# A change to a kernel

A Trainium2 kernel in raw Bass. Each change is traced through the code before it is run; then its result is given, and at the end why.

## The inputs

From the reference program:

~~~python
kernel_name = 'mk_macaron_d1_jaxref_r8_d968ab'
_drawn_inputs = setup_inputs
def setup_inputs(seed: int=0):
    np.random.seed(seed)
    _w = jnp.asarray
    def _L0_attn_setup():
        import jax, jax.numpy as jnp
        import numpy as np
        D_MODEL = 128
        N_HEADS = 4
        N_KV_HEADS = 2
        HEAD_DIM = D_MODEL // N_HEADS
        N_REP = N_HEADS // N_KV_HEADS
        EPS_RMS = 1e-06
        EPS_NORM = 1e-12
        def _rmsnorm(x, w):
            var = jnp.mean(jnp.square(x), axis=-1, keepdims=True)
            return x * jax.lax.rsqrt(var + EPS_RMS) * w
        def _l2norm(x):
            n = jnp.sqrt(jnp.sum(jnp.square(x), axis=-1, keepdims=True))
            return x / jnp.maximum(n, EPS_NORM)
        key = jax.random.key(seed)
        ks = jax.random.split(key, 8)
        B, L = (2, 512)
        s = 0.02
        return {'x': jax.random.normal(ks[0], (B, L, D_MODEL), dtype=jnp.float32), 'norm_w': jnp.ones((D_MODEL,), dtype=jnp.float32), 'Wq': jax.random.normal(ks[1], (D_MODEL, N_HEADS * HEAD_DIM), dtype=jnp.float32) * s, 'Wk': jax.random.normal(ks[2], (D_MODEL, N_KV_HEADS * HEAD_DIM), dtype=jnp.float32) * s, 'Wv': jax.random.normal(ks[3], (D_MODEL, N_KV_HEADS * HEAD_DIM), dtype=jnp.float32) * s, 'Wo': jax.random.normal(ks[4], (N_HEADS * HEAD_DIM, D_MODEL), dtype=jnp.float32) * s, 'gate': jnp.asarray(0.1, dtype=jnp.float32), 'log_temperature': jnp.asarray(np.log(10.0), dtype=jnp.float32)}
    _L0_attn_in = _L0_attn_setup()
    def _L0_ffn_setup():
        import jax, jax.numpy as jnp
        import numpy as np
        DIM = 128
        HIDDEN = 384
        SCALE = 1.0 / 127.0
        def _dequant(w_int, dtype):
            return w_int.astype(dtype) * jnp.asarray(SCALE, dtype)
        key = jax.random.key(seed)
        k_x, k_g, k_u, k_d = jax.random.split(key, 4)
        x = jax.random.normal(k_x, (4, 256, DIM), dtype=jnp.float32)
        w_gate = jax.random.randint(k_g, (HIDDEN, DIM), -127, 128, dtype=jnp.int32)
        w_up = jax.random.randint(k_u, (HIDDEN, DIM), -127, 128, dtype=jnp.int32)
        w_down = jax.random.randint(k_d, (DIM, HIDDEN), -127, 128, dtype=jnp.int32)
        return {'x': x, 'w_gate': w_gate, 'w_up': w_up, 'w_down': w_down}
    _L0_ffn_in = _L0_ffn_setup()
    _d = {'L0_attn_x': _L0_attn_in['x'], 'L0_attn_norm_w': _L0_attn_in['norm_w'], 'L0_attn_Wq': _L0_attn_in['Wq'], 'L0_attn_Wk': _L0_attn_in['Wk'], 'L0_attn_Wv': _L0_attn_in['Wv'], 'L0_attn_Wo': _L0_attn_in['Wo'], 'L0_attn_gate': _L0_attn_in['gate'], 'L0_attn_log_temperature': _L0_attn_in['log_temperature'], 'L0_ffn_w_gate': _L0_ffn_in['w_gate'], 'L0_ffn_w_up': _L0_ffn_in['w_up'], 'L0_ffn_w_down': _L0_ffn_in['w_down']}
    _x0 = _d['L0_attn_x']
    _d['L0_attn_x'] = jax.random.normal(jax.random.fold_in(jax.random.key(seed), 1), (8, 1024, 128), dtype=_x0.dtype)
    del _x0
    return _d
def setup_inputs(seed=0):
    import zlib
    import numpy as np
    out = dict(_drawn_inputs(seed))
    spreads = {'L0_attn_norm_w': (1.0, 0.6)}
    factors = {'L0_attn_Wq': 64.0, 'L0_attn_Wk': 64.0, 'L0_attn_Wv': 64.0, 'L0_attn_Wo': 64.0}
    for name, (base, spread) in spreads.items():
        noise = np.random.default_rng([zlib.crc32(name.encode()), seed]).standard_normal(out[name].shape)
        drawn = base * np.exp(spread * noise) if base else spread * noise
        out[name] = jnp.asarray(drawn.astype(out[name].dtype))
    for name, factor in factors.items():
        out[name] = (out[name] * factor).astype(out[name].dtype)
    return out
~~~

## The kernel

This version passes the check below. Parts that the changes do not touch are left out, as marked.

~~~python
import concourse.bass as bass
from concourse import mybir
from contextlib import ExitStack
dt = mybir.dt
ALU = mybir.AluOpType
ACT = mybir.ActivationFunctionType
AXX = mybir.AxisListType.X
def macaron_kernel(nc, x, norm_w, wq, wk, wv, wo, gate, log_temp, w_gate, w_up, w_down, out):
    f32, f16, bf16, i32 = dt.float32, dt.float16, dt.bfloat16, dt.int32
    P = 128
    B, L, D = x.shape
    HID = w_gate.shape[0]
    NJ = HID // P
    DQ, DK = wq.shape[1], wk.shape[1]
    HD = 32
    NH, NKV = DQ // HD, DK // HD
    NQK = NH + NKV
    TPC = 4
    CH = TPC * P
    NT = B * L // P
    NC = NT // TPC
    TPB = L // P
    QCS = L // CH
    LN_EPS, RMS_EPS, L2_MIN = 1e-5, 1e-6, 1e-12
    QSCALE = 64.0
    HOT = 32.0
# ... lines 27 to 30 left out
    with ctx:
        def sb(name, shape, d=f32):
            return ctx.enter_context(nc.sbuf_tensor(name, shape, d))
        def sem(name):
            return ctx.enter_context(nc.semaphore(name))
        X = sb("X", [P, NT, D])
        ident16 = sb("ident16", [P, P], f16)
        ident32 = sb("ident32", [P, P])
        causal = sb("causal", [P, P], bf16)
# ... lines 40 to 49 left out
        QKVO = sb("QKVO", [P, 2, DQ + 2 * DK + D], f16)
        NQKV = DQ + 2 * DK
# ... lines 52 to 59 left out
        hotflag = sb("hotflag", [1, 1], i32)
# ... lines 61 to 64 left out
        k_exp = sb("k_exp", [P, 1])
# ... lines 66 to 77 left out
        HL = [sb(f"HL{i}", [P, NJ, CH], f16) for i in range(2)]
        AMV = [sb(f"AMV{i}", [P, TPC, 2]) for i in range(2)]
        AN = [sb(f"AN{i}", [P, TPC, P]) for i in range(2)]
        AS = [sb(f"AS{i}", [P, 2, TPC, P], f16) for i in range(2)]
        rv = [sb(f"rv{i}", [P, TPC]) for i in range(2)]
        RMS = [sb(f"RMS{i}", [P, TPC]) for i in range(2)]
# ... lines 84 to 91 stand in the diff
        KT = [sb(f"KT{i}", [P, NKV, L], f16) for i in range(2)]
        V = [sb(f"V{i}", [P, TPB, NQKV]) for i in range(2)]
        PT = [sb(f"PT{i}", [P, NH, CH]) for i in range(2)]
        PVS = sb("PVS", [P, 2, CH])
        RD = sb("RD", [P, CH])
# ... lines 97 to 100 left out
        OH = sb("OH", [P, CH], f16)
        OL = sb("OL", [P, CH], f16)
        bank = [ctx.enter_context(nc.psum_tensor(f"bank{i}", [P, 2, CH], f32)) for i in range(4)]
        GU = bank[0:NJ]
        XP = bank[3][:, 0, :].bitcast(f16).rearrange("p (s n) -> p s n", s=2)
        DN = bank[3][:, 1, :].rearrange("p (t d) -> p t d", t=TPC)
# ... lines 107 to 112 stand in the diff
        (s_w, s_wo_in, s_one, s_wready, s_wprep, s_wt, s_wpe, s_kact, s_const) = [sem("s_" + n) for n in (
            "w", "wo_in", "one", "wready", "wprep", "wt", "wpe", "kact", "const")]
        (s_stat, s_rstd, s_xn, s_xh, s_xp, s_xt, s_gu, s_silu, s_h, s_hh, s_hl, s_dn,
         s_res, s_out) = [sem("s_" + n) for n in (
# ... lines 117 to 125 stand in the diff
                step(i, i)
            with eng.Fori(0, (n - head - tail) // 2) as it:
                for u in range(2):
# ... lines 129 to 131 left out
        def pipeline(eng, ops, early=(), after={}):
            lo, hi = min(o for o, _ in ops), max(o for o, _ in ops)
            first = 2 - lo
            first += (NC - hi - first) % 2
            def step(k, c):
                for off, op in ops:
                    if 0 <= k + off < NC and (op, k + off) not in early:
# ... lines 139 to 144 stand in the diff
            for i in range(NC - hi, NC - lo):
                step(i, i)
                if i in after:
                    after[i]()
# ... lines 149 to 155 left out
        def ffn_x_lo(e, k, c, ph, parity):
            if k % 2 != parity:
                return
            e.wait_ge(s_xh, c + NC * ph + 1)
            e.tensor_tensor(XS[k % 2][:, 1, :, :], XN[k % 2][:, :, :], XS[k % 2][:, 0, :, :],
                            ALU.subtract).then_inc(s_xl[k % 2], 2)
        def ffn_dve(e, ph, when, after={}):
            def stats(k, c):
                if ph == 0:
                    e.wait_ge(s_xin[k % 2], (c - k % 2) * 8 + 16)
                g = c + NC * ph
                if k >= 1 or ph:
                    e.wait_ge(s_stat, 2 * g)
                for t in range(TPC):
                    i = e.bn_stats(bns[:, t, :], tile(c, t))
                i.then_inc(s_stat, 1)
            def sums_there(k, c):
                e.wait_ge(s_stat, 2 * (c + NC * ph) + 1)
# ... lines 174 to 177 left out
            def normalise(k, c):
# ... lines 179 to 186 left out
            def hidden(k, c, j):
                n = (c + NC * ph) * NJ + j
                e.wait_ge(s_silu, n + 1)
                if k >= 1 or ph:
                    e.wait_ge(s_hh, n - NJ + 1)
                    e.wait_ge(s_hl, n - NJ + 1)
                e.scalar_tensor_tensor(H[j][:, :], SG[j][:, :], k_isilu[:, 0:1], GU[j][:, 1, :],
                                       ALU.mult, ALU.mult).then_inc(s_h, 1)
            def residual(k, c):
                e.wait_ge(s_dn, c + NC * ph + 1)
                e.scalar_tensor_tensor(tiles(c), DN, k_ffn[:, 0:1], tiles(c),
                                       ALU.mult, ALU.add).then_inc(s_res, 1)
            def x_lo(k, c):
                ffn_x_lo(e, k, c, ph, 1)
            stages = (stats, sums_there, aggregate)
            if ph:
                early = [[(op, c) for c in range(2) for op in stages] + [(normalise, 0)] +
                         [(op, 2) for op in stages] + [(normalise, 1)]]
            else:
                early = [[(op, 0) for op in stages] + [(normalise, 0)], [(op, 1) for op in stages]]
# ... lines 207 to 210 left out
            early = sum(early, [])
# ... lines 212 to 216 left out
        def ffn_pool(e, ph, when, after={}):
            def rstd(k, c):
                g = c + NC * ph
                e.wait_ge(s_stat, 2 * g + 2)
                if k >= 2 or ph:
                    e.wait_ge(s_xn, g - 1)
                e.tensor_tensor(RS[k % 2][:, :], MV[k % 2][:, :, 1], eps_ln[:, :], ALU.add)\
                    .then_inc(s_rstd, 1)
                e.wait_ge(s_rstd, 2 * g + 1)
                e.tensor_tensor(RS[k % 2][:, :], RS[k % 2][:, :], nhalf[:, 0:TPC], ALU.pow)\
                    .then_inc(s_rstd, 1)
            def h_lo(k, c, j):
                n = (c + NC * ph) * NJ + j
                e.wait_ge(s_hh, n + 1)
                e.tensor_tensor(HL[k % 2][:, j, :], H[j][:, :], HH[k % 2][:, j, :],
                                ALU.subtract).then_inc(s_hl, 1)
            def x_lo(k, c):
                ffn_x_lo(e, k, c, ph, 0)
            early = [(rstd, 0), (rstd, 1), (x_lo, 0)] if ph else [(rstd, 0), (x_lo, 0), (rstd, 1)]
            if when == 0:
                for op, c in early:
                    op(c, c)
                return
            pipeline(e, [(3, rstd), (2, x_lo)] +
                     [(0, lambda k, c, j=j: h_lo(k, c, j)) for j in range(NJ)], early, after)
        def ffn_act(e, ph, when, after={}):
            def x_hi(k, c):
                g = c + NC * ph
                e.wait_ge(s_xn, g + 1)
                if k >= 2 or ph:
                    e.wait_ge(s_xp, g - 1)
                e.activation(XS[k % 2][:, 0, :, :], XN[k % 2][:, :, :], ACT.Copy).then_inc(s_xh, 1)
            def xt_out(k, c):
                e.wait_ge(s_xp, c + NC * ph + 1)
                e.activation(XT[k % 2][:, :, :], XP, ACT.Copy).then_inc(s_xt, 1)
            def silu(k, c, j):
                n = (c + NC * ph) * NJ + j
                e.wait_ge(s_gu, n + 1)
                if k >= 1 or ph:
                    e.wait_ge(s_h, n - NJ + 1)
                e.activation(SG[j][:, :], GU[j][:, 0, :], ACT.Silu, scale=k_silu[:, 0:1])\
                    .then_inc(s_silu, 1)
            def h_hi(k, c, j):
                n = (c + NC * ph) * NJ + j
                e.wait_ge(s_h, n + 1)
                if j == 0 and (k >= 2 or ph):
# ... lines 263 to 269 stand in the diff
                return
            def op(f, j):
                return lambda k, c: f(k, c, j)
# ... lines 273 to 279 stand in the diff
                if k >= 1 or ph:
                    e.wait_ge(s_xt, g)
                for part in range(2):
                    for t in range(TPC):
                        i = e.transpose(XP[:, part, t * P:(t + 1) * P], XS[k % 2][:, part, t, :],
                                        ident16[:, :])
                i.then_inc(s_xp, 1)
            def gate_up(k, c, j):
                n = (c + NC * ph) * NJ + j
                if j == 0:
                    e.wait_ge(s_xt, c + NC * ph + 1)
                if k >= 1 or ph:
                    e.wait_ge(s_h, n - NJ + 1)
                for w in range(2):
                    passes = [(0, 0), (0, 1)] + [(1, 0)] * low
                    for a, (wp, xp) in enumerate(passes):
                        i = e.matmul(GU[j][:, w, :], WT[:, wp, w * NJ + j, :], XT[k % 2][:, xp, :],
                                     start=a == 0, stop=a == len(passes) - 1)
                i.then_inc(s_gu, 1)
            def down(k, c):
                g = c + NC * ph
                e.wait_ge(s_hl, (g + 1) * NJ)
                if k >= 1 or ph:
                    e.wait_ge(s_res, g)
                for t in range(TPC):
                    passes = [(hp, wp, j) for hp, wp in [(0, 0), (1, 0)] + [(0, 1)] * low
                              for j in range(NJ)]
                    for a, (hp, wp, j) in enumerate(passes):
                        i = e.matmul(DN[:, t, :],
                                     (HH, HL)[hp][k % 2][:, j, t * P:(t + 1) * P],
                                     WT[:, wp, 2 * NJ + j, :], start=a == 0,
                                     stop=a == len(passes) - 1)
                i.then_inc(s_dn, 1)
            early = [(x_t, 0)]
            if when == 0:
                x_t(0, 0)
# ... lines 316 to 322 stand in the diff
        USES = {0: [("x", 0), ("x", 1)], 1: [("qkv", 0, 0), ("qkv", 0, 1)],
                2: [("qkv", 1, 0), ("qkv", 1, 1)], 3: [("wo", 1)],
                7: [("t", 0, 0), ("t", 0, 1)], 8: [("t", 0, 2), ("wo", 0)],
                10: [("t", 1, 0), ("t", 1, 1)], 11: [("t", 1, 2)]}
        MOVED = {0: [], 1: [], 2: USES[0], 3: USES[1], 4: USES[2]}
# ... lines 328 to 333 stand in the diff
        def bank_uses(shift):
            def planned(us):
                return [v for u in us
                        for v in [u] + (row_uses(u[1]) if shift and u[0] == "t" and u[2] == 2 else [])]
# ... lines 338 to 351 left out
            PER = {a_cp: sum(u[0] == "qkv" for u in in_batch),
                   a_free: sum(u[0] != "qkv" for u in in_batch), a_full: len(in_batch)}
            def at_batch(s, k, b, v):
                return v if k is None or isinstance(b, int) else v + (b - k) * PER[s]
# ... lines 356 to 362 stand in the diff
            return uses_in, await_full, await_read, seq, USE
# ... lines 364 to 370 stand in the diff
                n = width(g)
                q0 = (qc + 1) * CH - n
                G = b * NG + g
                if k * NG + g >= 1:
                    e.wait_ge(a_exp, 2 * G + hp - 1)
                if hp == 0 and i == 0:
                    u = ("u", qc, 1) if shift else ("t", qc, 2)
                    await_read(e, *((k - 1, b - 1) if k else (None, None)), u)
                diag = i >= TPC * qc
                for h in range(2):
                    o = SCORES[hp][:, h, 0:n]
                    i_ = e.matmul(o, KT[k % 2][:, hp, i * P:(i + 1) * P],
                                  QT[k % 2][:, 2 * hp + h, q0:q0 + n], start=True, stop=True)
                if diag:
                    for h in range(2):
                        i_ = e.matmul(SCORES[hp][:, h, 0:P], ident16[:, :], causal[:, :], start=False,
                                      stop=True, skip_group_check=True)
                i_.then_inc(a_s, 1)
            def weigh(k, b, g):
# ... lines 390 to 392 left out
                e.wait_ge(a_exp, 2 * G + 2)
                again = i == 0 and k * QCS + qc >= 1
                if again:
                    e.wait_ge(a_pvc, 2 * (b * QCS + qc) - 1)
# ... lines 397 to 401 left out
                if again:
                    e.wait_ge(a_pvc, 2 * (b * QCS + qc))
                for h in range(NH):
                    i_ = e.matmul(PVD[HD * h:HD * h + HD, 1, CH - n:CH], ones32[:, :],
                                  PT[g % 2][:, h, 0:n], start=i == 0, stop=done,
                                  skip_group_check=True)
                i_.then_inc(a_pv, 1)
# ... lines 409 to 424 stand in the diff
                            i_ = e.transpose(m16[:, (part * TPC + t) * P:(part * TPC + t + 1) * P],
                                             AS[half][:, part, t, :], ident16[:, :])
# ... lines 427 to 436 stand in the diff
                    if u[0] == "t":
                        e.wait_ge(a_lo, rb * 2 + u[1] + 1)
                        e.wait_ge(a_h2, rb * 2 + u[1] + 1)
                    else:
                        e.wait_ge(a_mx, (rb * 2 + u[1] + 1) * 3)
                    for h in range(2):
                        for t in range(TPC):
                            i_ = e.transpose(
                                m16[:, (h * TPC + t) * P:(h * TPC + t + 1) * P],
                                ST[u[1]][:, t, 2 * u[2] + h, :, :].rearrange("p s d -> p (s d)"),
                                ident16[:, :])
                elif u[0] == "m":
                    half, h, t, kb = u[1:]
                    if (h, t, kb) == (0, 0, 0):
# ... lines 451 to 471 stand in the diff
            def step(k, b):
                for g in range(NG):
# ... lines 474 to 480 left out
                    if k == 0 and g == 0:
                        for u in late:
                            use(None, None, u)
# ... lines 484 to 491 stand in the diff
                n = width(g)
                G = b * NG + g
                for hp in range(2):
                    e.wait_ge(a_s, 2 * G + hp + 1)
                    if hp == 0 and k * NG + g >= 2:
                        e.wait_ge(a_pv, G - 1)
                    e.activation(PT[g % 2][:, 2 * hp:2 * hp + 2, 0:n], SCORES[hp][:, :, 0:n], ACT.Exp,
                                 scale=k_exp[:, 0:1]).then_inc(a_exp, 1)
            def x_hi(m, half, k, b):
                e.wait_ge(a_xn, m + 1)
                if m is not half:
                    await_full(e, k, b, ("x", half))
                e.activation(AS[half][:, 0, :, :], AN[half][:, :, :], ACT.Copy).then_inc(a_xh, 1)
            def qkv_out(kk, m, k, b, half):
                for c in range(2):
                    src = await_full(e, k, b, ("qkv", half, c))
                    t0 = half * TPC + 2 * c
                    e.activation(V[kk % 2][:, t0:t0 + 2, :], src.rearrange("p (t n) -> p t n", t=2),
                                 ACT.Copy).then_inc(a_cp, 1)
                await_read(e, k, b, ("qkv", half, 1))
                t0 = half * TPC
                if not (isinstance(m, int) and m < 1):
                    e.wait_ge(a_ss, 2 * m - 1)
                e.activation(SQ[:, :, :], V[kk % 2][:, t0:t0 + TPC, 0:DQ + DK], ACT.Square)\
                    .then_inc(a_sq, 1)
            def stack_hi(m, half):
                e.wait_ge(a_qn, m + 1)
                e.activation(ST[half][:, :, :, 0, :], QN[half][:, :, :, :], ACT.Copy).then_inc(a_hi, 1)
            def o_hi(m):
                e.wait_ge(a_on, m + 1)
                e.activation(OH[:, :], ON[:, :], ACT.Copy).then_inc(a_oh, 1)
            def pv_out(m, G, first=False):
                e.wait_ge(a_pv, G)
                if not first:
                    e.wait_ge(a_on, m)
# ... lines 527 to 539 stand in the diff
                    if g == 0 and k >= 1:
                        pv_out(b * 2 - 1, b * NG)
                    if g == G0:
# ... lines 543 to 566 left out
        def att_pool(e, first=None):
            def rstds(m, half):
# ... lines 569 to 571 left out
                e.tensor_tensor(rv[half][:, :], AMV[half][:, :, 1], eps_ln[:, :], ALU.add).then_inc(a_coef, 1)
                e.wait_ge(a_coef, 5 * m + 1)
                e.tensor_tensor(RMS[half][:, :], rv[half][:, :], eps_rms[:, :], ALU.mult).then_inc(a_coef, 1)
# ... lines 575 to 579 left out
                e.tensor_tensor(A1[half][:, :], rv[half][:, :], one[:, :], ALU.add).then_inc(a_coef, 1)
                e.tensor_tensor(B1[half][:, :], rv[half][:, :], AMV[half][:, :, 0], ALU.mult).then_inc(a_coef, 1)
            def x_lo(m, half):
# ... lines 583 to 585 left out
            def norms(m, half):
                e.wait_ge(a_ss, 2 * m + 2)
                if not (isinstance(m, int) and m < 2):
                    e.wait_ge(a_qn, m - 1)
                e.tensor_tensor(R[half][:, :, :], SS[half][:, :, :],
                                nhalf[:, :].rearrange("p (t h) -> p t h", t=TPC), ALU.pow)\
                    .then_inc(a_r, 1)
            def stack_lo(m, half):
                e.wait_ge(a_hi, m + 1)
                e.tensor_tensor(ST[half][:, :, 0:NH, 2, :], QN[half][:, :, 0:NH, :],
                                ST[half][:, :, 0:NH, 0, :], ALU.subtract)
                e.tensor_tensor(ST[half][:, :, NH:NQK, 1, :], QN[half][:, :, NH:NQK, :],
                                ST[half][:, :, NH:NQK, 0, :], ALU.subtract).then_inc(a_lo, 1)
            def o_lo(m):
                e.wait_ge(a_oh, m + 1)
                e.tensor_tensor(OL[:, :], ON[:, :], OH[:, :], ALU.subtract).then_inc(a_ol, 1)
# ... lines 602 to 612 stand in the diff
            def step(k, b):
                m0 = 2 * (b + 1)
                nxt = k + 1 < B
# ... lines 616 to 633 left out
        def att_dve(e, shift, first=None):
            _, await_full, await_read, _, _ = bank_uses(shift)
            def stats(m, c, half):
                if not (isinstance(m, int) and m < 2):
                    e.wait_ge(a_coef, 5 * m - 5)
                if not (isinstance(m, int) and m < 1):
                    e.wait_ge(a_stat, 2 * m)
                for t in range(TPC):
                    i = e.bn_stats(bns[:, t, :], tile(c, t))
                i.then_inc(a_stat, 1)
                e.wait_ge(a_stat, 2 * m + 1)
                e.memset(bridge[:, :], 0.0)
                for t in range(TPC):
                    i = e.bn_aggr(AMV[half][:, t, :], bns[:, t, :])
                i.then_inc(a_stat, 1)
            def normalise(m, c, half):
# ... lines 650 to 656 left out
            def add_norm(m, c, half):
# ... lines 658 to 663 left out
            def xt_out(k, b, half):
                src = await_full(e, k, b, ("x", half))
                e.tensor_copy(XT[half][:, :, :], src.bitcast(f16).rearrange("p (s n) -> p s n", s=2))\
                    .then_inc(a_free, 1)
            def sums(m, half):
                e.wait_ge(a_sq, m + 1)
                if not (isinstance(m, int) and m < 2):
                    e.wait_ge(a_r, m - 1)
                e.tensor_reduce(SS[half][:, :, :], SQ[:, :, :].rearrange("p t (h d) -> p t h d", d=HD),
                                AXX, ALU.add).then_inc(a_ss, 1)
                e.wait_ge(a_ss, 2 * m + 1)
                e.tensor_scalar(SS[half][:, :, :], SS[half][:, :, :], 1.0 / (QSCALE * QSCALE), k_lim[:, 0:1],
                                ALU.mult, ALU.max).then_inc(a_ss, 1)
            def unit(kk, m, half):
                e.wait_ge(a_r, m + 1)
# ... lines 679 to 686 left out
            def stack_hi2(m, half):
# ... lines 688 to 691 left out
                e.tensor_copy(ST[half][:, :, NH:NQK, 2, :], ST[half][:, :, NH:NQK, 0, :]).then_inc(a_h2, 1)
            def t_out(kk, k, b, half, j, u="t"):
                src = await_full(e, k, b, (u, half, j)).bitcast(f16)
# ... lines 695 to 697 left out
                e.tensor_copy(dst, src).then_inc(a_free, 1)
            def transposed(kk, m, k, b, half):
# ... lines 700 to 703 left out
                for _, h, t, kb in [u[1:] for u in row_uses(half) if u[0] == "m"]:
                    src = await_full(e, k, b, ("m", half, h, t, kb))
                    e.tensor_reduce(MX[:, kb, t, h:h + 1], src[:, 0:CH if kb < half else (t + 1) * P],
                                    AXX, ALU.max).then_inc(a_free, 1)
                await_read(e, k, b, ("m", half, NH - 1, TPC - 1, half))
                e.tensor_tensor(MN[:, :, :], MX[:, 0, :, :], MX[:, half, :, :], ALU.max)\
                    .then_inc(a_mx, 1)
                e.wait_ge(a_mx, 3 * m + 1)
                e.tensor_scalar(ST[half][:, :, 0:NH, 3, 0], MN[:, :, :], -1.0, None, ALU.mult)\
                    .then_inc(a_mx, 1)
                e.wait_ge(a_mx, 3 * m + 2)
                e.scalar_tensor_tensor(ST[half][:, :, 0:NH, 3, 1], MN[:, :, :], -1.0,
                                       ST[half][:, :, 0:NH, 3, 0], ALU.mult, ALU.subtract)\
                    .then_inc(a_mx, 1)
                for j in range(2):
                    t_out(kk, k, b, half, j, "u")
            def o_norm(m, first=False):
                e.wait_ge(a_pvc, 2 * m + 2)
                if not first:
                    e.wait_ge(a_ol, m)
                e.reciprocal(RD[:, :], PVS[:, 1, :]).then_inc(a_rd, 1)
                e.wait_ge(a_rd, m + 1)
                e.tensor_tensor(ON[:, :], PVS[:, 0, :], RD[:, :], ALU.mult).then_inc(a_on, 1)
            def wo_out(k, b, u, c):
# ... lines 728 to 747 stand in the diff
                add_norm(2 + half, 2 + half, half)
            def step(k, b):
                m0 = (b + 1) * 2
                nxt = k + 1 < B
# ... lines 752 to 782 left out
                if k + 2 < B:
                    add_norm(m0 + 2, m0 + 2, 0)
                    add_norm(m0 + 3, m0 + 3, 1)
# ... lines 786 to 793 stand in the diff
                att(e, False)
        on_all = [[0, P], [1, 1]]
        @block.sync
        def _(e):
            e.dma_start(X[:, 0:TPC, :], xt[:, 0:TPC, :]).then_inc(s_xin[0], 16)
            e.dma_start(w_int[:, 0:NJ, :], w_gate.rearrange("(j p) d -> p j d", p=P)).then_inc(s_w, 16)
# ... lines 800 to 808 left out
            for c in range(NC):
                e.wait_ge(s_res, NC + c + 1)
                e.dma_start(ot[:, c * TPC:(c + 1) * TPC, :], X[:, c * TPC:(c + 1) * TPC, :])\
                    .then_inc(s_out, 16)
            e.wait_ge(s_out, NC * 16)
        @block.gpsimd
        def _(e):
# ... lines 816 to 826 left out
            e.memset(ST[0][:, :, NH:NQK, 3, 0:2], 1.0)
            e.memset(ST[1][:, :, NH:NQK, 3, 0:2], 1.0)
            for m in (ident16, ident32):
                e.affine_select(out=m[:, :], in_=m[:, :], compare_op=ALU.not_equal, fill=1.0, base=0,
                                pattern=[[-1, P]], channel_multiplier=1)
# ... lines 832 to 840 stand in the diff
        def _(e):
            e.dma_start(qkvo[:, 0:DQ], wq).then_inc(s_wo_in, 16)
            e.dma_start(qkvo[:, DQ:DQ + DK], wk).then_inc(s_wo_in, 16)
            e.dma_start(qkvo[:, DQ + DK:NQKV], wv).then_inc(s_wo_in, 16)
            e.dma_start(qkvo[:, NQKV:], wo).then_inc(s_wo_in, 16)
# ... lines 846 to 849 left out
            e.activation(k_exp[:, :], lt_t[:, :], ACT.Exp).then_inc(s_kact, 1)
            ffn_act(e, 0, 0)
            w16 = WT[:, :, :, :].rearrange("p s j n -> p (s j) n")
            for r in range(3):
                e.wait_ge(s_wpe, 3 + r)
                lo, hi = 8 * r, min(8 * r + 8, 6 * NJ)
# ... lines 856 to 864 stand in the diff
            n = [0]
            def link(i):
                n[0] += 1
                i.then_inc(s_one, 1)
                e.wait_ge(s_one, n[0])
# ... lines 870 to 886 left out
            e.tensor_scalar(m4[:, 3:4], m4[:, 2:3], 2.0, None, ALU.mult).then_inc(s_wprep, 1)
# ... lines 888 to 902 left out
            link(e.tensor_scalar(k_silu[:, :], pw[:, 0:1], 1.0 / 127.0, None, ALU.mult))
            link(e.reciprocal(k_isilu[:, :], k_silu[:, :]))
# ... lines 905 to 910 stand in the diff
            def attention_weights():
                link(e.tensor_scalar(qkvo[:, 0:NQKV], qkvo[:, 0:NQKV], ipw[:, 2:3], None, ALU.mult))
                link(e.tensor_scalar(qkvo[:, NQKV:], qkvo[:, NQKV:], ipw[:, 3:4], None, ALU.mult))
                link(e.tensor_copy(QKVO[:, 0, :], qkvo[:, :]))
                link(e.tensor_tensor(QKVO[:, 1, :], qkvo[:, :], QKVO[:, 0, :], ALU.subtract))
                link(e.tensor_scalar(k_lim[:, :], ipw[:, 2:3], ipw[:, 2:3], None, ALU.mult))
# ... lines 917 to 933 stand in the diff
            e.wait_ge(s_const, 2)
            e.wait_ge(s_wprep, 1)
            e.matmul(bank[0][0:4, 0, 0:P], colmax[:, :], ident32[:, :], is_transpose=True,
# ... lines 937 to 948 left out
            e.matmul(bank[1][0:1, 1, 0:P], lomax[:, :], ident32[:, :], is_transpose=True,
                     start=True, stop=True).then_inc(s_wpe, 1)
            ffn_pe(e, 0, 0, 0)
# ... lines 952 to 968 stand in the diff
    import numpy as _np
    import concourse.bacc as _bacc
    from concourse.bass_utils import run_bass_kernel_spmd as _run
# ... lines 972 to 985 left out
~~~

## The check

Each version is built for the chip and then run in the instruction-level simulator with its race detector on. The run must end, and the outputs must be finite and agree with the reference within bounds. A version can fail by a data race, a semaphore race, a deadlock, NaN or inf, wrong values, a read of memory that it has not written, or a refusal by the build. The simulator fills memory that was never written with NaN and refuses most reads of bytes that still belong to an earlier tile.

## Change 1, to the kernel above

~~~diff
--- before.py
+++ after.py
@@ -84,8 +84,11 @@
         A1 = [sb(f"A1{i}", [P, TPC]) for i in range(2)]
         B1 = [sb(f"B1{i}", [P, TPC]) for i in range(2)]
         SQ = sb("SQ", [P, TPC, NQK * HD])
-        SS = [sb(f"SS{i}", [P, TPC, NQK]) for i in range(2)]
-        R = [sb(f"R{i}", [P, TPC, NQK]) for i in range(2)]
+        SS2 = sb("SS", [P, 2, TPC, NQK])
+        R2 = sb("R", [P, 2, TPC, NQK])
+        RT = sb("RT", [P, 2, TPC, NQK])
+        SS = [SS2[:, i, :, :] for i in range(2)]
+        R = [R2[:, i, :, :] for i in range(2)]
         QN = [sb(f"QN{i}", [P, TPC, NQK, HD]) for i in range(2)]
         ST = [sb(f"ST{i}", [P, TPC, NQK, 4, HD], f16) for i in range(2)]
         QT = [sb(f"QT{i}", [P, NH, L], f16) for i in range(2)]
@@ -107,6 +110,7 @@
         SCORES = bank[0:2]
         PVD = bank[2][:, :, :]
         MB = [bank[3][:, i, :] for i in range(2)]
+        FB = [bank[0][:, i, :] for i in range(2)]
         w_bank = [bank[2][:, 0, :], bank[2][:, 1, :], bank[0][:, 1, :]]
         s_xl = [sem(f"s_xl{i}") for i in range(2)]
         s_xin = [sem(f"s_xin{i}") for i in range(2)]
@@ -117,9 +121,9 @@
             "stat", "rstd", "xn", "xh", "xp", "xt", "gu", "silu", "h", "hh", "hl", "dn",
             "res", "out")]
         (a_stat, a_rstd, a_coef, a_xn, a_y, a_xh, a_xl, a_sq, a_ss, a_r, a_qn, a_hi, a_h2, a_lo, a_full,
-         a_free, a_cp, a_s, a_exp, a_pv, a_pvc, a_rd, a_on, a_oh, a_ol, a_mx) = [sem("a_" + n) for n in (
+         a_free, a_cp, a_s, a_exp, a_pv, a_pvc, a_rd, a_on, a_oh, a_ol, a_mx, a_nr) = [sem("a_" + n) for n in (
             "stat", "rstd", "coef", "xn", "y", "xh", "xl", "sq", "ss", "r", "qn", "hi", "h2", "lo",
-            "full", "free", "cp", "s", "exp", "pv", "pvc", "rd", "on", "oh", "ol", "mx")]
+            "full", "free", "cp", "s", "exp", "pv", "pvc", "rd", "on", "oh", "ol", "mx", "nr")]
         block = ctx.enter_context(nc.Block())
         def drive(eng, step, n, head, tail):
             for i in range(head):
@@ -139,6 +143,8 @@
                         op(k + off, c + off)
             for i in range(-hi, first):
                 step(i, i)
+                if i in after:
+                    after[i]()
             with eng.Fori(0, (NC - hi - first) // 2) as it:
                 for u in range(2):
                     step(first + u, it * 2 + (first + u))
@@ -263,7 +269,7 @@
                     e.wait_ge(s_dn, c + NC * ph - 1)
                 e.activation(HH[k % 2][:, j, :], H[j][:, :], ACT.Copy)\
                     .then_inc(s_hh, 1)
-            early = [(x_hi, 0), (x_hi, 1)] if ph else [(x_hi, 0)]
+            early = [(x_hi, 0), (x_hi, 1), (xt_out, 0)] if ph else [(x_hi, 0)]
             if when == 0:
                 for op, c in early:
                     op(c, c)
@@ -273,7 +279,7 @@
             pipeline(e, [(2, x_hi), (0, op(silu, 1)), (0, op(h_hi, 0)), (0, op(silu, 2)),
                          (0, op(h_hi, 1)), (1, op(silu, 0)), (0, op(h_hi, 2)), (2, xt_out)],
                      early, after)
-        def ffn_pe(e, ph, low, when=1):
+        def ffn_pe(e, ph, low, when=1, after={}):
             def x_t(k, c):
                 g = c + NC * ph
                 e.wait_ge(s_xl[k % 2], g - k % 2 + 2)
@@ -316,7 +322,7 @@
                 return
             pipeline(e, [(1, x_t), (0, lambda k, c: gate_up(k, c, 1)),
                          (0, lambda k, c: gate_up(k, c, 2)), (1, lambda k, c: gate_up(k, c, 0)),
-                         (-1, down)], early)
+                         (-1, down)], early, after)
         groups = [(qc, i) for qc in range(QCS) for i in range(TPC * (qc + 1))]
         NG = len(groups)
         G0 = TPC
@@ -328,6 +334,9 @@
         FIRST = [("x", 0), ("x", 1)] + [("qkv", h, c) for h in range(2) for c in range(2)] + \
                 [("t", 0, j) for j in range(3)]
         LATE = [("t", 1, j) for j in range(3)]
+        EARLY = FIRST[0:6]
+        def slot(n):
+            return FB[n % 2] if n < len(FIRST) else MB[n % 2]
         def row_uses(half):
             return [("m", half, h, t, kb) for h in range(NH) for t in range(TPC)
                     for kb in range(half + 1)] + [("u", half, j) for j in range(2)]
@@ -356,7 +365,7 @@
             def await_full(e, k, b, u):
                 n = USE[k, u][0]
                 e.wait_ge(a_full, at_batch(a_full, k, b, n + 1))
-                return MB[n % 2]
+                return slot(n)
             def await_read(e, k, b, u):
                 n, s, v = USE[k, u]
                 e.wait_ge(s, at_batch(s, k, b, v))
@@ -364,7 +373,7 @@
         def width(g):
             qc, i = groups[g]
             return CH - max(0, i - TPC * qc) * P
-        def att_pe(e, shift):
+        def att_pe(e, shift, early=None):
             uses_in, _, await_read, seq, USE = bank_uses(shift)
             def scores(k, b, g, hp):
                 qc, i = groups[g]
@@ -409,16 +418,18 @@
             def use(k, b, u):
                 rb = 0 if k is None else b + 1 if u[0] != "wo" else b - u[1]
                 n = USE[k, u][0]
-                q = n % 2
+                MBq = slot(n)
                 if n >= 2:
                     pk, pu = seq[n - 2]
                     if k is None or isinstance(b, int):
                         await_read(e, pk, pk, pu)
                     else:
                         await_read(e, pk, b + (pk - k), pu)
-                m16 = MB[q].bitcast(f16)
+                m16 = MBq.bitcast(f16)
                 if u[0] == "x":
                     half = u[1]
+                    if k is None and half == 0:
+                        e.wait_ge(s_h, (NC - 1) * NJ + 1)
                     e.wait_ge(a_xl, rb * 2 + half + 1)
                     for part in range(2):
                         for t in range(TPC):
@@ -427,10 +438,12 @@
                 elif u[0] == "qkv":
                     half = u[1]
                     await_read(e, k, b, ("x", half))
+                    if k is None:
+                        e.wait_ge(s_wready, 2)
                     for t in range(2):
                         tt = 2 * u[2] + t
                         for a, (xp, wp) in enumerate([(0, 0), (1, 0), (0, 1)]):
-                            i_ = e.matmul(MB[q][:, t * NQKV:(t + 1) * NQKV],
+                            i_ = e.matmul(MBq[:, t * NQKV:(t + 1) * NQKV],
                                           XT[half][:, xp, tt * P:(tt + 1) * P],
                                           QKVO[:, wp, 0:NQKV], start=a == 0, stop=a == 2)
                 elif u[0] in "tu":
@@ -451,21 +464,28 @@
                         await_read(e, k, b, ("t", half, 2))
                     kp = 0 if k is None else (k + 1) % 2
                     n_ = CH if kb < half else (t + 1) * P
-                    i_ = e.matmul(MB[q][:, 0:n_], QT[kp][:, h, half * CH + t * P:half * CH + t * P + P],
+                    i_ = e.matmul(MBq[:, 0:n_], QT[kp][:, h, half * CH + t * P:half * CH + t * P + P],
                                   KT[kp][:, h // 2, kb * CH:kb * CH + n_], start=True, stop=True)
                     if kb == half:
-                        i_ = e.matmul(MB[q][:, t * P:(t + 1) * P], causal[:, :], ident16[:, :],
+                        i_ = e.matmul(MBq[:, t * P:(t + 1) * P], causal[:, :], ident16[:, :],
                                       start=False, stop=True, skip_group_check=True)
                 else:
                     e.wait_ge(a_ol, rb * 2 + u[1] + 1)
                     for t in range(TPC):
                         for a, (o_, wp) in enumerate([(OH, 0), (OL, 0), (OH, 1)]):
-                            i_ = e.matmul(MB[q][:, t * P:(t + 1) * P], o_[:, t * P:(t + 1) * P],
+                            i_ = e.matmul(MBq[:, t * P:(t + 1) * P], o_[:, t * P:(t + 1) * P],
                                           QKVO[:, wp, NQKV:], start=a == 0, stop=a == 2)
                 i_.then_inc(a_full, 1)
             first = [u for k, u in seq if k is None and u[:2] not in (("t", 1), ("m", 1), ("u", 1))]
             late = [u for k, u in seq if k is None and u not in first]
-            for u in first:
+            if early is not None:
+                for u in early:
+                    use(None, None, u)
+                return
+            for u in FIRST[len(EARLY):]:
+                use(None, None, u)
+            e.wait_ge(s_res, NC)
+            for u in first[len(FIRST):]:
                 use(None, None, u)
             scores(0, 0, 0, 0)
             scores(0, 0, 0, 1)
@@ -484,8 +504,16 @@
                     for u in uses_in(k, g):
                         use(k, b, u)
             drive(e, step, B, 1, 3)
-            use(B, B, ("wo", 1))
-            await_read(e, B, B, ("wo", 1))
+            for u in (("wo", 1), ("wo", 0)):
+                await_read(e, B - 1, B - 1, u)
+            ffn_pe(e, 1, 0, 0)
+        def last_wo(e):
+            e.wait_ge(a_ol, B * QCS)
+            for t in range(TPC):
+                for a, (o_, wp) in enumerate([(OH, 0), (OL, 0), (OH, 1)]):
+                    i = e.matmul(MB[1][:, t * P:(t + 1) * P], o_[:, t * P:(t + 1) * P],
+                                 QKVO[:, wp, NQKV:], start=a == 0, stop=a == 2)
+            i.then_inc(a_full, 1)
         def att_act(e, shift, first=None):
             _, await_full, await_read, _, _ = bank_uses(shift)
             def exps(k, b, g):
@@ -527,13 +555,14 @@
                 for i in range(2):
                     e.activation(PVS[:, i, :], PVD[:, i, :], ACT.Copy).then_inc(a_pvc, 1)
             if first is not None:
-                x_hi(first[1], first[1], None, None)
+                if first[0] == "x_hi":
+                    x_hi(first[1], first[1], None, None)
+                else:
+                    qkv_out(0, first[1], None, None, first[1])
                 return
-            for half in range(2):
-                qkv_out(0, half, None, None, half)
             stack_hi(0, 0)
+            stack_hi(1, 1)
             exps(0, 0, 0)
-            stack_hi(1, 1)
             def step(k, b):
                 m0 = 2 * (b + 1)
                 for g in range(NG):
@@ -602,11 +631,9 @@
             if first is not None:
                 {"rstds": rstds, "x_lo": x_lo}[first[0]](first[1], first[1])
                 return
-            norms(0, 0)
             stack_lo(0, 0)
-            norms(1, 1)
+            stack_lo(1, 1)
             rstds(2, 0)
-            stack_lo(1, 1)
             rstds(3, 1)
             x_lo(2, 0)
             x_lo(3, 1)
@@ -728,20 +755,40 @@
                 src = await_full(e, k, b, u).rearrange("p (t d) -> p t d", t=TPC)
                 e.scalar_tensor_tensor(tiles(c), src, k_wo[:, 0:1], tiles(c), ALU.mult, ALU.add)\
                     .then_inc(a_free, 1)
+            def first_norms():
+                e.wait_ge(a_ss, 4)
+                e.tensor_scalar(R2[:, :, :, :].bitcast(i32), SS2[:, :, :, :].bitcast(i32), -0.5,
+                                float(0x5f3759df), ALU.mult, ALU.add).then_inc(a_nr, 1)
+                for r in range(3):
+                    e.wait_ge(a_nr, 3 * r + 1)
+                    e.scalar_tensor_tensor(RT[:, :, :, :], R2[:, :, :, :], -0.5, SS2[:, :, :, :],
+                                           ALU.mult, ALU.mult).then_inc(a_nr, 1)
+                    e.wait_ge(a_nr, 3 * r + 2)
+                    e.tensor_tensor(RT[:, :, :, :], RT[:, :, :, :], R2[:, :, :, :], ALU.mult)\
+                        .then_inc(a_nr, 1)
+                    e.wait_ge(a_nr, 3 * r + 3)
+                    i = e.scalar_tensor_tensor(R2[:, :, :, :], RT[:, :, :, :], 1.5, R2[:, :, :, :],
+                                               ALU.add, ALU.mult)
+                    i.then_inc(a_nr if r < 2 else a_r, 1 if r < 2 else 2)
             if first is not None:
-                {"stats": stats, "normalise": normalise, "add_norm": add_norm}[first[0]](
-                    first[1], first[1], first[1])
+                if first[0] == "xt_out":
+                    xt_out(None, None, first[1])
+                elif first[0] == "sums":
+                    sums(first[1], first[1])
+                elif first[0] == "norms":
+                    first_norms()
+                else:
+                    {"stats": stats, "normalise": normalise, "add_norm": add_norm}[first[0]](
+                        first[1], first[1], first[1])
                 return
-            for half in range(2):
-                xt_out(None, None, half)
-            sums(0, 0)
-            sums(1, 1)
-            stats(2, 2, 0)
-            stats(3, 3, 1)
             for half in range(2):
                 unit(0, half, half)
                 stack_hi2(half, half)
+            for half in range(2):
                 transposed(0, half, None, None, half)
+                if half == 0:
+                    stats(2, 2, 0)
+                    stats(3, 3, 1)
             for half in range(2):
                 normalise(2 + half, 2 + half, half)
             for half in range(2):
@@ -786,8 +833,7 @@
             drive(e, step, B, 1, 3)
             o_norm(B * 2 - 1)
             wo_out(B, B, ("wo", 1), B * 2 - 1)
-        def by_heat(e, att):
-            hot = e.value_load(hotflag[0:1, 0:1], min_val=0, max_val=1)
+        def by_heat(e, hot, att):
             with e.If(hot > 0):
                 att(e, True)
             with e.Else():
@@ -832,9 +878,8 @@
             e.affine_select(out=causal[:, :], in_=causal[:, :], compare_op=ALU.is_ge, fill=MASKED,
                             base=0, pattern=[[1, P]], channel_multiplier=-1).then_inc(s_const, 1)
             ffn_pool(e, 0, 0)
-            ffn_pool(e, 0, 1, {NC - 3: lambda: att_pool(e, ("rstds", 0)),
-                               NC - 2: lambda: att_pool(e, ("rstds", 1)),
-                               NC - 1: lambda: [att_pool(e, ("x_lo", h)) for h in range(2)]})
+            ffn_pool(e, 0, 1, {NC - 3: lambda: [att_pool(e, ("rstds", h)) for h in range(2)],
+                               NC - 2: lambda: [att_pool(e, ("x_lo", h)) for h in range(2)]})
             att_pool(e)
             ffn_pool(e, 1, 1)
         @block.scalar
@@ -856,9 +901,11 @@
                 src = w_bank[r].bitcast(f16).rearrange("p (j n) -> p j n", n=P)
                 e.activation(w16[:, lo:hi, :], src[:, 0:hi - lo, :], ACT.Copy).then_inc(s_wt, 1)
             e.wait_ge(s_wready, 1)
-            ffn_act(e, 0, 1, {NC - 1: lambda: [att_act(e, False, ("x_hi", h)) for h in range(2)]})
+            hot = e.value_load(hotflag[0:1, 0:1], min_val=0, max_val=1)
+            ffn_act(e, 0, 1, {NC - 2: lambda: [att_act(e, False, ("x_hi", h)) for h in range(2)],
+                              NC - 1: lambda: [att_act(e, False, ("qkv", h)) for h in range(2)]})
             e.wait_ge(s_wready, 2)
-            by_heat(e, att_act)
+            by_heat(e, hot, att_act)
             ffn_act(e, 1, 1)
         @block.vector
         def _(e):
@@ -905,6 +952,8 @@
             link(e.tensor_scalar(k_ffn[:, :], k_silu[:, :], k_silu[:, 0:1], 0.5 / 127.0, ALU.mult,
                                  ALU.mult))
             link(e.tensor_scalar(k_ffn[:, :], k_ffn[:, :], pw[:, 1:2], None, ALU.mult))
+            e.wait_ge(s_kact, 1)
+            link(e.tensor_scalar(hotflag[:, :], k_exp[0:1, 0:1], HOT, None, ALU.is_gt))
             e.wait_ge(s_wpe, 6)
             link(e.tensor_reduce(lo1[:, :], bank[1][0:1, 1, 0:P], AXX, ALU.max))
             e.tensor_scalar(loflag[:, :], lo1[:, :], 0.0, None, ALU.is_gt).then_inc(s_wready, 1)
@@ -917,17 +966,18 @@
                 link(e.tensor_scalar(k_lim[:, :], k_lim[:, :], (L2_MIN / QSCALE) ** 2, 1e-37, ALU.mult,
                                      ALU.max))
                 link(e.tensor_scalar(k_wo[:, :], gate_t[:, :], pw[:, 2:3], pw[:, 3:4], ALU.mult, ALU.mult))
-                e.wait_ge(s_kact, 1)
-                link(e.tensor_scalar(hotflag[:, :], k_exp[0:1, 0:1], HOT, None, ALU.is_gt))
                 e.tensor_scalar(k_exp[:, :], k_exp[:, :], 1.0 / (QSCALE * QSCALE), None, ALU.mult)\
                     .then_inc(s_wready, 1)
             def first_rows(stage):
                 for half in range(2):
                     att_dve(e, False, (stage, half))
-            ffn_dve(e, 0, 1, {NC - 4: lambda: first_rows("stats"),
-                              NC - 1: lambda: (first_rows("normalise"), attention_weights()),
-                              NC: lambda: first_rows("add_norm")})
-            by_heat(e, att_dve)
+            hot = e.value_load(hotflag[0:1, 0:1], min_val=0, max_val=1)
+            ffn_dve(e, 0, 1, {NC - 4: lambda: (first_rows("stats"), attention_weights()),
+                              NC - 3: lambda: first_rows("normalise"),
+                              NC - 2: lambda: first_rows("add_norm"),
+                              NC - 1: lambda: first_rows("xt_out"),
+                              NC: lambda: (first_rows("sums"), att_dve(e, False, ("norms",)))})
+            by_heat(e, hot, att_dve)
             ffn_dve(e, 1, 1)
         @block.tensor
         def _(e):
@@ -952,17 +1002,15 @@
             e.wait_ge(s_wt, 3)
             e.wait_ge(s_wready, 1)
             low = e.value_load(loflag[0:1, 0:1], min_val=0, max_val=1)
-            def ffn(ph):
+            hot = e.value_load(hotflag[0:1, 0:1], min_val=0, max_val=1)
+            def ffn(ph, after):
                 with e.If(low > 0):
-                    ffn_pe(e, ph, 1)
+                    ffn_pe(e, ph, 1, 1, after)
                 with e.Else():
-                    ffn_pe(e, ph, 0)
-            ffn(0)
-            e.wait_ge(s_res, NC)
-            e.wait_ge(s_wready, 2)
-            by_heat(e, att_pe)
-            ffn_pe(e, 1, 0, 0)
-            ffn(1)
+                    ffn_pe(e, ph, 0, 1, after)
+            ffn(0, {NC - 1: lambda: att_pe(e, False, EARLY)})
+            by_heat(e, hot, att_pe)
+            ffn(1, {-1: lambda: last_wo(e)})
 _INS = ["L0_attn_x", "L0_attn_norm_w", "L0_attn_Wq", "L0_attn_Wk", "L0_attn_Wv", "L0_attn_Wo",
         "L0_attn_gate", "L0_attn_log_temperature", "L0_ffn_w_gate", "L0_ffn_w_up", "L0_ffn_w_down"]
 def kernel(**inputs):
~~~

### Trace

1. Hunks in order.
   - SS and R become halves of SS2 and R2; RT is new (2·4·6·4 = 192 bytes per partition).
   - FB is the two 2 KiB halves of bank[0]; semaphore a_nr is new.
   - `pipeline` runs hooks in its prologue as well.
   - ffn_act's phase-1 early list gains xt_out(0); ffn_pe takes hooks.
   - EARLY and `slot` put uses 0..8 in FB and later ones in MB.
   - `use` gains waits on s_h and s_wready; att_pe splits into an early part and the rest, and ends with x_t(0) of phase 1. last_wo writes MB[1].
   - ACT and DVE move first-batch stages into phase-0 hooks, and Pool moves rstds(1) and x_lo to earlier hooks; first_norms replaces Pool's norms(0) and norms(1).
   - hotflag is computed earlier and loaded earlier.

2. Sizes. B=8, L=1024, NT=64, NC=16, NJ=3, NH=4, NKV=2, NG=12. FIRST has 2+4+3 = 9 entries, EARLY the first 6.

3. Do the hooks run? PE has hi=1, lo=-1, first=3; its tail is range(15,17), so key 15 runs, and -1 runs in the prologue. ACT's tail is 14..15, with keys 14 and 15. Pool's is 13..15, with keys 13 and 14. DVE already had keys 12 and 16, so its tail covers 12..16. No key falls inside a Fori.

4. Is bank[0] free for use 0? gate_up(15,0) is issued at PE step 14. Its readers are silu(15,0) and hidden(15,0). The new `e.wait_ge(s_h, (NC - 1) * NJ + 1)` is s_h>=46, and hidden n=45 raises s_h to 46 after waiting on s_silu>=46. Both readers are finished, so the bank is free.

5. Does DVE's early xt_out overwrite XT while ffn reads it? XT[1] is read by gate_up(15,1) and (15,2) at PE step 15, before the hook. DVE waits for a_full>=1 from a later matmul, and the Trainium skill's TensorE page says MATMULs complete in program order. The overwrite is ordered.

6. Deadlock in the phase-0 tail.
   - DVE after 12 runs stats(0), stats(1) and the attention weights. Pool after 13 runs rstds. DVE after 13 runs normalise, which uses those.
   - Pool reaches that hook after h_lo(13). That needs hidden(13) and ACT step 13, whose silu(14,0) needs gate_up(14,0) of PE step 13. None of it needs DVE step 14.
   - DVE after 14 runs add_norm, ACT after 14 x_hi, Pool after 14 x_lo, PE after 15 the x transposes. PE step 15 has already issued gate_up(15,1), gate_up(15,2) and down(14).
   - DVE step 15 must hold residual(14), not residual(15). Its op list is left out, but key NC in the earlier dictionary shows lo=-1, and the residual is the last stage.

7. Does PE's early part wait on anything behind down(15)? qkv(0,0), n=2, waits for x0 read by DVE after 15. qkv(1,0) and qkv(1,1), n=4 and 5, wait for reads of n=2 and 3, which are ACT's copies. ACT's second Square waits a_ss>=1 from sums(0), which DVE runs after residual(15), so after down(15). PE waits only for copies of half 0, so it reaches down(15). down(15)'s h_lo(15) needs ACT h_hi(15), issued before qkv_out. No cycle.

8. QKVO readiness: the wait removed before by_heat reappears as `e.wait_ge(s_wready, 2)` in the first qkv uses; DVE increments it after step 12. hotflag is linked before the loflag instruction that raises s_wready to 1, and PE and ACT load after that wait. DVE loads after `link` waited. k_exp is scaled only later, so the threshold sees the unscaled value.

9. FB against later writers. scores(0,0,0,0) writes bank[0] after await_read of ("t",0,2), n=8, or of ("u",0,1) when shifted; DVE's a_free order covers n=6 and 7, and n=6 and 7 themselves waited for the ACT copies of 4 and 5. MB first serves n=9, after `e.wait_ge(s_res, NC)`, so DN has been read; XP was read when s_xt reached 16. The shifted plan inserts rows after t(0,2), index 8, so uses 0..8 number the same in both plans.

10. Is the last wo use odd, as last_wo's fixed MB[1] requires? Unshifted: 12 first uses, 13 at k=0 (no wo 1), 6·14 = 84, then 2 at k=7, giving 111 before it. Index 111 is odd. Shift adds 18+34 = 52 per batch, which is even. DVE waits a_full for that same index and last_wo adds the one increment.

11. End of attention. x_t(0) writes MB[0] after both k=7 wo reads (n=109 in MB[1], n=110 in MB[0]). gate_up(0,0) overwrites SCORES[0]; PE's last weigh already waited `a_exp, 2 * G + 2`. PVD is rewritten by gate_up(0,2) only after last_wo, whose a_ol>=16 follows the last PVS copy. down(0) rewrites MB[1] after s_hl>=51, and the needed hidden(0) comes behind the last wo_out on DVE, a strict FIFO. last_wo reads OH and OL after a_ol.

12. Can xt_out(0) in ACT's early list block o_hi of the last half? It needs x_t(0), which needs Pool's x_lo(0). The place of the early calls in ACT and Pool is in lines left out, so this is not decided by printed lines. If the ACT call follows o_hi, or Pool's x_lo precedes the last o_lo, there is no cycle.

13. first_norms. The start is -0.5·bits + 1597463007 through fp32; the VectorE page says integers are converted and exact only below 2^24. Near 2^30 the spacing is at most 128 units of 2^-23, about 1e-5 relative, harmless to a seed. Three Newton steps take about 3.4% to 1.7e-3, then 5e-6, then fp32 rounding. R·(1.5 - 0.5·SS·R²) is what the operands form. With SS>=1e-37, R is about 3e18 and (R·SS)·R does not overflow.

14. Counts there: a_nr goes 1; 2,3,4; 5,6,7; 8,9, and each wait equals the preceding total. a_r gains 2, serving unit(0) and unit(1). Pool's first norms is then m=2, after a_ss>=6 from later DVE sums, so Pool's increments are ordered after DVE's.

15. Reordered starts. DVE runs unit 0, stack_hi2, unit 1, stack_hi2; ACT runs stack_hi 0 and 1 before exps; Pool runs stack_lo 0 and 1 before rstds(2). stats(2) waits a_coef>=5 and a_stat>=4, both met in phase 0. The late t uses follow scores(0,0,0), which need nothing from transposed(1).

16. Weighing. No fault follows from the printed lines. The riskiest new access is FB in bank[0] while phase 0 is still running; the s_h>=46 wait closes it at the start, and the await_read in scores at the end. The open risks are the unseen position of the early xt_out (a hang) and the int32 seed instruction. The forecast is a pass.

Verdict before the run: it passes the check (chance of passing: 80 in 100).

### Result

The version passed the check. It also gave the right result on a Trainium2 chip.

## Why change 1 passed

A near version deadlocked:

~~~text
DeadlockException: Deadlock detected!
simulate(): machine quiescent with 17 timeline(s) still parked — deadlock:
  core 0 I-11352: parked on SemWait { wait: SyncWait { sync_type: semaphore, id: 142, ant_name: Some("a_free"), wait_mode: sem_ge_imm, wait_value: Some(3), wait_reg: None }, receive_overhead_ns: 12 }
  core 0 I-1862: parked on SemWait { wait: SyncWait { sync_type: semaphore, id: 144, ant_name: Some("a_s"), wait_mode: sem_ge_imm, wait_value: Some(1), wait_reg: None }, receive_overhead_ns: 8 }
[cut]
~~~

From that version to this one:

~~~diff
--- before.py
+++ after.py
@@ -562,6 +562,6 @@
                 return
             stack_hi(0, 0)
+            stack_hi(1, 1)
             exps(0, 0, 0)
-            stack_hi(1, 1)
             def step(k, b):
                 m0 = 2 * (b + 1)
~~~

The order of three engines (ACT, PE and DVE) at the start of attention is the fragile part. On DVE the new first loop puts `stack_hi2(half, half)` for both halves ahead of `transposed(0, half, None, None, half)`. stack_hi2 copies `ST[half][:, :, NH:NQK, 0, :]`, which ACT's stack_hi writes. Its wait is left out, but that dependence means DVE cannot reach transposed(0) until ACT has run stack_hi(1, 1).

ACT must therefore issue `stack_hi(1, 1)` before `exps(0, 0, 0)`, as it does here. The near version has it after exps, and the cycle is:

- ACT in exps waits for `a_s` 1, which scores(0, 0, 0, 0) on PE raises.
- PE comes to scores only after its t uses of half 0. Use 8, ("t", 0, 2), waits for the read of use 6, ("t", 0, 0), which is the third a_free increment, the first after the two x reads.
- That increment belongs to t_out in transposed(0) on DVE, behind stack_hi2(1, 1), which needs ACT.

The message shows I-11352 parked on `a_free` 3 and I-1862 on `a_s` 1. In the printed lines those are the waits of PE at use 8 and of ACT in exps. The rest of the message is cut. ACT, like DVE, is strict FIFO by the Trainium skill's TensorE page, so neither can pass its blocked instruction. The rule that decides it is this cycle in the code.

The trace in hindsight. The forecast was right, but the trace did not close the decisive risk. Step 15 noted that "ACT runs stack_hi 0 and 1 before exps" and did not ask whether the reverse would hang; with DVE's two stack_hi2 calls ahead of transposed(0) it does. Step 16 named FB as the riskiest place instead.

Step 7's "PE waits only for copies of half 0" holds only among ACT's copies: the early uses also wait for DVE's reads of x(0), which the step itself names, and of x(1), and for a_xl, s_h 46 and s_wready 2. Its conclusion stands.

The result settles step 12's early xt_out, which hangs nothing in simulator or on chip, and the int32 seed of step 13. DVE's stage offsets in step 6, and the per-batch schedule in step 10, rested partly on left-out lines.

To carry over. When a change moves both halves of a stage ahead of later work on one in-order engine, check that each producer engine issues both halves before any instruction whose wait depends on that later work.
